# A change to a kernel

A Trainium2 kernel in raw Bass. Each change is traced through the code before it is run; then its result is given, and at the end why.

## The inputs

From the reference program:

~~~python
kernel_name = 'mk_gnn_resnorm_d2_gnn_r8_e5a633'
~~~

The reference program's inputs, by name, type and shape:

~~~text
x: float32 [6250, 256]
src: int32 [100000]
dst: int32 [100000]
L0_gnn_weight: float32 [512, 256]
L0_gnn_bias: float32 [256]
L1_gnn_W_gc: float32 [256, 256]
L1_gnn_b_gc: float32 [256]
L1_gnn_W_res: float32 [256, 256]
L1_gnn_b_res: float32 [256]
L1_gnn_Wg: float32 [256, 64]
L1_gnn_bg: float32 [64]
L1_gnn_w1: float32 [64, 256, 512]
L1_gnn_b1: float32 [64, 512]
L1_gnn_w2: float32 [64, 512, 256]
L1_gnn_b2: float32 [64, 256]
L1_gnn_gamma: float32 [256]
L1_gnn_beta: float32 [256]
~~~

## The kernel

This version passes the check below. Parts that the changes do not touch are left out, as marked.

~~~python
from contextlib import ExitStack
import concourse.bass as bass
from concourse import mybir
F32 = mybir.dt.float32
BF16 = mybir.dt.bfloat16
I32 = mybir.dt.int32
I16 = mybir.dt.int16
U8 = mybir.dt.uint8
F16 = mybir.dt.float16
U32 = mybir.dt.uint32
ALU = mybir.AluOpType
ACT = mybir.ActivationFunctionType
AX = mybir.AxisListType.X
P = 128
QUAD = 4
# ... lines 16 to 18 left out
WINS = GROUP // QUAD
SPAN = 16
PANELS = P // SPAN
SPLIT = 25
TABS = 3
# ... lines 24 to 41 left out
def wait_count(eng, sem, count):
    if not isinstance(count, int) or count > 0:
        eng.wait_ge(sem, count)
def dense_plan():
    first, tile = [], 0
    for m, n in PANEL_TILES:
        first.append(tile)
        tile += m * n
    groups, used = [], [0, 0, 0]
    for counts in GROUP_PANELS:
        units, slot = [], 0
        for kind, n in enumerate(counts):
            m = PANEL_TILES[kind][0]
            for _ in range(0, n, max(1, QUAD // m)):
                for u in range(max(1, m // QUAD)):
                    t = first[kind] + m * used[kind] + QUAD * u
# ... lines 58 to 78 left out
def gnn_kernel(nc, x, src, dst, w0, bias0, w_gc, b_gc, w_res, b_res, w_gate, b_gate,
               w1, b1, w2, b2, gamma, beta, out):
    N, D = x.shape
    EDGES = src.shape[0]
    NE, _, H = w1.shape
    DC = D // P
# ... lines 85 to 96 left out
    CODES = SPAN * NT
# ... lines 98 to 106 left out
    first_unit, first_panel, first_code = [], [], []
    u = p = 0
    for units in units_at:
        first_unit.append(u)
        first_panel.append(p)
        u += len(units)
        p += sum(last for unit in units for _, _, _, _, last in unit[2])
    NU, NPAN = u, p
    panels_by = [PANELS * (w + 1) for w in range(ND)]
    assert NU * QUAD == TD and NPAN == PANELS * ND
# ... lines 117 to 121 left out
    for L in range(2):
# ... lines 123 to 125 left out
        for st in range(ST + 1):
# ... lines 127 to 143 left out
    YROWS = 2 * NT * P
    TURNS = -(-NT // 4)
    SLOTS = NE * CAP
    MAXBLK = NE + ASSIGN // P
    BL = -(-(MAXBLK + 8) // 8) * 8
    h_d = nc.dram_tensor("h_scratch", (NT * P, D), F32).ap()
    x2_d = nc.dram_tensor("x2_scratch", (NT * P, D), F32).ap()
    y_d = nc.dram_tensor("y_scratch", (YROWS, D), F32).ap()
    y01_d = nc.dram_tensor("y01_scratch", (NT * P, D), F32).ap()
    slot_d = nc.dram_tensor("slot_scratch", (SLOTS + P, 1), I32).ap()
    with ExitStack() as ctx:
        def sb(name, shape, dt):
            return ctx.enter_context(nc.sbuf_tensor(name, shape, dt))
        def sem(name):
            return ctx.enter_context(nc.semaphore(name))
        acc = sb("acc", [P, DC, ACCW], F32)
        X = sb("X", [P, NT, D], F32)
        Y = sb("Y", [P, NT, D], F32)
        idx_t = sb("idx_t", [P, ET], I32)
        rel_t = sb("rel_t", [P, ET - TD], BF16)
        code_t = sb("code_t", [P, TD], F32)
        codes3 = sb("codes", [P, 3, CODES], BF16)
        iota_code = sb("iota_code", [P, CODES], F16)
        far_t = sb("far_t", [P, ET], I16)
        lohi_t = sb("lohi_t", [P, 4, ET], U8)
        win_row = sb("win_row", [1, NWIN - QROW0 + NPAN], I32)
        gath = sb("gath", [P, 2, GROUP, D], F32)
        onehot = sb("onehot", [P, 2, GROUP, WIN], F32)
        oh_lo = sb("oh_lo", [P, TABS, 2, 4, P], BF16)
        oh_hi = sb("oh_hi", [P, TABS, 2, 4, NT], BF16)
        xT = sb("xT", [P, DC, P], F32)
        w0_s = sb("w0_s", [P, 2 * DC, D], F32)
        wg_s = sb("wg_s", [P, DC, NE], F32)
        ident = sb("ident", [P, P], F32)
        iota_lo = sb("iota_lo", [P, P], BF16)
        iota_hi = sb("iota_hi", [P, NT], BF16)
        bias_s = sb("bias_s", [P, D], F32)
        bias2_s = sb("bias2_s", [P, D], F32)
        ys = bias2_s
        zero_s = sb("zero_s", [P, D // 2], F32)
        bg_s = sb("bg_s", [P, NE], F32)
        rdeg = sb("rdeg", [P, 6, NT], F32)
        DEG_IN, DEG_OUT, R_IN, RS_IN, RS_OUT, TMP = range(6)
        flag_s = sb("flag_s", [1, 1], I32)
        small = sb("small", [P, 8], F32)
        ones_f = sb("ones_f", [P, P], F32)
        blk_n = sb("blk_n", [1, 1], I32)
        banks = [ctx.enter_context(nc.psum_tensor(f"bank{i}", [P, 512], F32)) for i in range(8)]
# ... lines 192 to 199 stand in the diff
            w0_s[:, DC:2 * DC, :].rearrange("p c n -> p (c n)")[:, 0:CODES // 2].bitcast(BF16)]
        RC = len(codes)
        cols = CH * ROW
        srcI, dstI = (yflat[:, k * cols:(k + 1) * cols].bitcast(I32) for k in range(2))
        srcF, dstF = (yflat[:, k * cols:(k + 1) * cols] for k in range(2, 4))
        srcT, dstT, relT, maskT, hiT, tmpT, srcN, dstN = (
            yflat[:, 4 * cols + k * ET:4 * cols + (k + 1) * ET] for k in range(8))
        rows = yflat[0:1, 4 * cols + 8 * ET:]
        half_min, row_min = rows[:, 0:2 * NWIN], rows[:, 2 * NWIN:3 * NWIN]
        pair_min = rows[:, 3 * NWIN:3 * NWIN + PANEL_TILES[0][1]]
        base_row = rows[:, 3 * NWIN + QUAD * 4:3 * NWIN + QUAD * 4 + ET]
        assert 4 * cols + 8 * ET + 3 * NWIN + QUAD * 4 + ET <= NT * D
        wmin = small[:, 0:2 * CH]
        gflat = gath[:, :, :, :].rearrange("p a k d -> p (a k d)")
        aflat = acc[:, :, :].rearrange("p c n -> p (c n)")
        at = [0]
        def carve(flat, n, pattern=None, dt=F32, **dims):
            a = flat[:, at[0]:at[0] + n]
            at[0] += n
            if dt is not F32:
                a = a.bitcast(dt)
            return a.rearrange(pattern, **dims) if pattern else a
        sums_s = carve(gflat, 2 * D, "p (b c n) -> p b c n", b=2, c=DC)
        blk_e, blk_s, blk_new = (gflat[0:1, 2 * D + k * BL:2 * D + (k + 1) * BL].bitcast(I32) for k in range(3))
        assert 3 * BL <= 2 * D + 2 * D
        x2_s = carve(gflat, 2 * D, "p (b d) -> p b d", b=2)
        junk = carve(gflat, 2 * D, "p (b d) -> p b d", b=2)
        stats = carve(gflat, 6 * NT, "p (t s) -> p t s", s=6)
        row_t = carve(gflat, 8 * NT, "p (k t) -> p k t", k=8)
        SS, RN, SUM, DIFF, VAR, RSTD, NMR, T0 = range(8)
        assert at[0] <= 2 * GROUP * D
        chunk_stats = carve(gflat, DC * TURNS * 6, "p (c u s) -> p c u s", c=DC, s=6)
        col_stat = carve(gflat, 2 * DC, "p (c s) -> p c s", c=DC)
        gamma_c, beta_c, root_c, scale_c, shift_c = (carve(gflat, DC) for _ in range(5))
        row_eps = carve(gflat, 1)
        row_stat = carve(gflat, 2 * NT, "p (t s) -> p t s", s=2)
        PAIR = 2 * 2 * D
        assert at[0] <= 2 * GROUP * D - PAIR
        slot_flat = [onehot[:, h, :, :].rearrange("p k w -> p (k w)") for h in range(2)] + [
            w0_s[:, :, :].rearrange("p c n -> p (c n)"), gflat[:, 2 * GROUP * D - PAIR:2 * GROUP * D]]
        y01_s = [f.rearrange("p (w t d) -> p w t d", w=2, t=2) for f in slot_flat]
        x2T = junk.rearrange("p b (c n) -> p b c n", c=DC)
        at[0] = 4 * D + 2 * D
        G = SEVEN
        logit = carve(gflat, G * NE, "p (t e) -> p t e", t=G)
        top8 = carve(gflat, 8 * G, "p (t e) -> p t e", t=G)
        top8i = carve(gflat, 8 * G, "p (t e) -> p t e", t=G, dt=U32)
        top2f = carve(gflat, 2 * G)
        both = carve(gflat, G * NE // 2, "p (t e) -> p t e", t=G, dt=BF16)
        before = carve(gflat, NE // 2, dt=BF16)
# ... lines 250 to 255 left out
        pick = oh_lo[:, :, :, :, :].rearrange("p a s t n -> p (a s t n)").bitcast(F32)[:, 0:2 * G * NE] \
# ... lines 257 to 315 left out
        evac_done = sem("evac_done")
# ... lines 317 to 325 left out
        acc_step = sem("acc_step")
# ... lines 327 to 364 left out
        rank_mm = sem("rank_mm")
        slots_ready = sem("slots_ready")
        route_step = sem("route_step")
        slots_stored = [sem(f"slots_stored{b}") for b in range(2)]
        route_const = sem("route_const")
        blk_mm = sem("blk_mm")
        blk_step = sem("blk_step")
        blocks_ready = sem("blocks_ready")
        bid_full = [sem(f"bid_full{b}") for b in range(2)]
        w1_full = [sem(f"w1_full{b}") for b in range(2)]
        w2_full = [sem(f"w2_full{b}") for b in range(2)]
        gid_step = sem("gid_step")
        xg_full = [sem(f"xg_full{b}") for b in range(2)]
        xg_turned = sem("xg_turned")
        xgT_ready = sem("xgT_ready")
        b1_turned = sem("b1_turned")
        b1T_ready = sem("b1T_ready")
        mm1_done = sem("mm1_done")
        gelu_done = sem("gelu_done")
        mm2_done = sem("mm2_done")
        yo_ready = sem("yo_ready")
        yo_stored = [sem(f"yo_stored{b}") for b in range(2)]
        y_full = [sem(f"y_full{k}") for k in range(PAIR_SLOTS)]
        ya_added = sem("ya_added")
        yb_added = sem("yb_added")
        last_in = sem("last_in")
        y_turned = sem("y_turned")
        yT_kept = sem("yT_kept")
        col_step = sem("col_step")
        col_root = sem("col_root")
        affine_done = sem("affine_done")
        rows_summed = sem("rows_summed")
        rows_known = sem("rows_known")
        rows_rooted = sem("rows_rooted")
        norm_known = sem("norm_known")
        out_ready = sem("out_ready")
        out_stored = sem("out_stored")
        def spaced_wait(eng, s, count):
            if isinstance(count, int):
                wait_count(eng, s, count)
            else:
                eng.wait_ge(s, count)
                eng.sem_inc(spacer, 1)
        def parts(tiles):
            if isinstance(tiles[-1], int) and tiles[-1] == NT - 1:
                return [(0, 2, P, 0), (2, 2, P, 1), (4, 2, P, 2), (6, 1, LAST, 3)]
            return [(0, 2, P, 0), (2, 2, P, 1), (4, 3, P, 2)]
        turn_units = [(i, min(4, NT - i)) for i in range(0, NT, 4)]
# ... lines 413 to 418 stand in the diff
            return d[ds(first, n * rows), :].rearrange("(t p) d -> p t d", p=rows)
        def bcast(vec, n=P):
            return vec.rearrange("(a n) -> a n", a=1).to_broadcast([n, vec.shape[0]])
        def load_w2(eng, e, b, cond=None):
            eng.dma_start(w2_s[:, b, :, :], w2[ds(e, 1), :, :].rearrange(
                "a (c p) d -> p (a c) d", p=P), cond=cond).then_inc(w2_full[b], 16)
            eng.dma_start(b2_s[:, b, :], b2[ds(e, 1), :].to_broadcast([P, D]), cond=cond
                         ).then_inc(w2_full[b], 16)
        def weights_of(eng, blk):
            e = eng.value_load(blk_e[0:1, ds(blk, 1)], min_val=0, max_val=NE - 1)
            return e, eng.value_load(blk_new[0:1, ds(blk, 1)], min_val=0, max_val=1) > 0
        block = ctx.enter_context(nc.Block())
        @block.sync
        def _(sp):
            n_full = FULL - (CH - 1) * P
            for vec, t, loaded in ((src, srcI, src_in), (dst, dstI, dst_in)):
                tv = t.rearrange("p (c e) -> p c e", c=CH)
                sp.dma_start(tv[:, 0:CH - 1, :], vec[0:(CH - 1) * P * ROW].rearrange(
                    "(c p e) -> p c e", p=P, e=ROW)).then_inc(loaded, 16)
            sp.wait_ge(pads_set, 2)
            for vec, t, loaded in ((src, srcI, src_in), (dst, dstI, dst_in)):
                tv = t.rearrange("p (c e) -> p c e", c=CH)
                sp.dma_start(tv[0:n_full, CH - 1, :], vec[(CH - 1) * P * ROW:FULL * ROW]
                             .rearrange("(p e) -> p e", e=ROW)).then_inc(loaded, 16)
                sp.dma_start(tv[n_full:n_full + 1, CH - 1, 0:REST],
                             vec[FULL * ROW:EDGES].rearrange("(p e) -> p e", p=1)
                             ).then_inc(loaded, 16)
            sp.wait_ge(fill_set, 2)
            sp.dma_start(slot_d.rearrange("(p s) a -> p (s a)", p=P), fill).then_inc(slots_cleared, 16)
            def load_x(k, n):
                sp.dma_start(X[:, SEVEN * k:SEVEN * k + n, :], tile_rows(x, P * SEVEN * k, n, P)).then_inc(x_in[k], 16)
            w0v = w0.rearrange("(c p) n -> p c n", p=P)
            load_x(0, SEVEN)
            sp.dma_start(w0_s[:, 0:DC, :], w0v[:, 0:DC, :]).then_inc(weights_in, 16)
            sp.dma_start(bias_s[:, :], bcast(bias0)).then_inc(weights_in, 16)
            sp.dma_start(wg_s[:, :, :], w_gate.rearrange("(c p) n -> p c n", p=P)).then_inc(weights_in, 16)
            sp.dma_start(bg_s[:, :], bcast(b_gate)).then_inc(weights_in, 16)
            for k in range(1, SEVEN - 1):
                load_x(k, SEVEN)
            load_x(SEVEN - 1, SEVEN - 1)
            sp.dma_start(X[0:LAST, NT - 1, :], x[P * (NT - 1):N, :]).then_inc(x_in[SEVEN - 1], 16)
            def store_ys(L):
                for i in range(NT):
                    sp.wait_ge(prep_done, NT * L + i + 1)
                    sp.dma_start(y01_d[P * i:P * (i + 1), :], ys[:, :]).then_inc(ys_stored, 16)
            def load_back(L):
                sp.wait_ge(ys_stored, 16 * NT * (L + 1))
                sp.wait_ge(dense_done, ND * (L + 1))
# ... lines 467 to 478 left out
            def store_h(_, tiles):
                for first, n, _, k in parts(tiles):
                    sp.wait_ge(h_ready, tiles[first] + n)
                    sp.dma_start(tile_rows(h_d, P * tiles[first], n, P), Y[:, ds(tiles[first], n), :]
# ... lines 483 to 498 left out
            def load_ids(blk, b):
                first = sp.value_load(blk_s[0:1, ds(blk, 1)], min_val=0, max_val=SLOTS)
                sp.dma_start(bids_all[:, ds(blk, 1)], slot_d[ds(first, P), :]).then_inc(bid_full[b], 16)
            def load_w1(e, b, cond=None):
                sp.dma_start(w1_s[:, b, :, :], w1[ds(e, 1), :, :].rearrange(
                    "a (c p) h -> p (a c) h", p=P), cond=cond).then_inc(w1_full[b], 16)
                sp.dma_start(b1r_s[0:HC, b, :], b1[ds(e, 1), :].rearrange(
# ... lines 506 to 633 left out
                                bounds_check=SLOTS - 1, oob_is_err=False).then_inc(slots_stored[b], 16)
            in_pairs(pool, NG7, store_slots)
            pool.wait_ge(blocks_ready, 1)
            pool.wait_ge(x2_stored, 16 * NT)
            pairs = pool.value_load(blk_n[0:1, 0:1], min_val=2, max_val=(BL - 8) // 2)
            pool.wait_ge(y_cleared, 16 * NT)
            def gather_rows(blk, b):
                spaced_wait(pool, gid_step, 3 * (blk + 1))
                pool.indirect_dma_start(
                    out=xg_s[:, b, :], out_offset=None, in_=x2_d,
                    in_offset=bass.IndirectOffsetOnAxis(ap=gid_s[:, b:b + 1], axis=0)).then_inc(xg_full[b], 16)
            for b in range(2):
                gather_rows(b, b)
            pool.wait_ge(xg_turned, 1)
            gather_rows(2, 0)
            def blocks(j):
                for b in range(2):
                    blk = 2 * j + b
                    spaced_wait(pool, xg_turned, blk + 2)
                    gather_rows(blk + 3, 1 - b)
                    spaced_wait(pool, yo_ready, blk + 1)
                    pool.indirect_dma_start(
                        out=y_d, in_=yo_s[:, b, :], in_offset=None,
                        out_offset=bass.IndirectOffsetOnAxis(ap=bids_s[:, b:b + 1], axis=0),
                        bounds_check=ASSIGN - 1, oob_is_err=False).then_inc(yo_stored[b], 16)
            with pool.Fori(0, pairs) as j:
                blocks(j)
        @block.scalar
        def _(act):
            for n, t in enumerate((srcT, srcT, dstT, dstT)):
                c = n % CH
                m = P if c < CH - 1 else LASTROWS
                act.wait_ge(tabs_turned, n + 1)
                act.activation(t[:, c * ROW:c * ROW + QUAD * m].rearrange("p (q h) -> p q h", h=QUAD),
                               banks[4 + n][:, :].rearrange("p (h q) -> p q h", h=QUAD)[:, 0:m, :],
                               ACT.Copy).then_inc(tabs_done, 1)
            def turned_x(L, i):
                act.wait_ge(x_turned, NT * L + i + 1)
                act.activation(xT[:, :, :], TB[:, 0:D].rearrange("p (c n) -> p c n", c=DC),
                               ACT.Copy).then_inc(xT_ready, 1)
            def keep_panels(st):
                n = first_panel[st]
                code = QUAD * first_unit[st]
                for w, _, unit_parts in units_at[st]:
                    for slot, _, tiles, _, last in unit_parts:
                        code += tiles
                        if last:
                            act.wait_ge(code_done, code)
# ... lines 682 to 689 stand in the diff
                if st < NT:
                    act.dma_start(y_d[2 * P * st:2 * P * (st + 1), :].rearrange("(p r) (a d) -> p (r a) d", p=P, a=2),
                                  zero_s[:, :].unsqueeze(1).to_broadcast([P, 4, D // 2])).then_inc(y_cleared, 16)
                keep_panels(st)
                if st < NT:
                    turned_x(0, st)
                    act.wait_ge(prep_mm, st + 1)
                    wait_count(act, ys_stored, 16 * st)
                    act.activation(ys[:, :], MB[:, 0:D], ACT.Copy).then_inc(prep_done, 1)
            act.wait_ge(deg_ready, 1)
            act.activation(rdeg[:, RS_IN, :], rdeg[:, R_IN, :], ACT.Sqrt)
            act.activation(rdeg[:, RS_OUT, :], rdeg[:, TMP, :], ACT.Sqrt).then_inc(sqrt_done, 1)
            act.wait_ge(sums_final, 1)
            def stage_first(i):
                spaced_wait(act, sums_mm, i - 1)
                act.activation(sums_s[:, 0, :, :], acc[:, :, ds(P * i, P)], ACT.Copy
                               ).then_inc(sums_staged[0], 1)
            def square(_, tiles):
                if len(tiles) == 2:
                    stage_first(tiles[0] + 2)
                for b, i in enumerate(tiles):
                    spaced_wait(act, squares, i - 1)
                    spaced_wait(act, sums_used, i + 1)
                    act.activation(junk[:, b, :], Y[:, ds(i, 1), :].rearrange("p a d -> p (a d)"), ACT.Square,
                                   accum_out=row_t[:, SS, ds(i, 1)]).then_inc(squares, 1)
            def squares_of(s, groups):
                n = G * len(groups)
                for q in range(0, n, 2):
                    square(q, [2 * G * s + t for t in (q, q + 1) if t < n])
                spaced_wait(act, squares, 2 * G * s + n)
                act.activation(row_t[:, RN, ds(2 * G * s, n)], row_t[:, SS, ds(2 * G * s, n)], ACT.Sqrt
                               ).then_inc(norms_done, 1)
            stage_first(0)
            in_pairs(act, NG7, squares_of)
            act.wait_ge(rsqrt_asked, 1)
            act.activation(row_t[:, RSTD, :], row_t[:, VAR, :], ACT.Sqrt).then_inc(sqrt_done, 1)
            def scale_h(group, tiles):
                for b, i in enumerate(tiles):
                    spaced_wait(act, x1_ready, i + 1)
                    act.activation(Y[:, ds(i, 1), :].rearrange("p a d -> p (a d)"), X[:, ds(i, 1), :].rearrange("p a d -> p (a d)"), ACT.Copy,
                                   scale=rdeg[:, RS_OUT, ds(i, 1)]).then_inc(h_ready, 1)
            in_sevens(act, NT, scale_h)
            for i in range(NT):
                turned_x(1, i)
            def stage_sums(tiles):
                for b, i in enumerate(tiles):
                    spaced_wait(act, sums_mm, NT + i - 1)
                    act.activation(sums_s[:, b, :, :], acc[:, :, ds(P * i, P)], ACT.Copy
                                   ).then_inc(sums_staged[b], 1)
            def keep_x2(tiles):
                for b, i in enumerate(tiles):
                    act.wait_ge(x2_turned, i + 1)
                    act.activation(x2T[:, b, :, :], banks[2 + b][:, 0:D].rearrange("p (c n) -> p c n", c=DC),
                                   ACT.Copy).then_inc(x2T_ready, 1)
                for b, i in enumerate(tiles):
                    spaced_wait(act, x2_ready, i + 1)
                    act.activation(Y[:, ds(i, 1), :].rearrange("p a d -> p (a d)"), x2_s[:, b, :], ACT.Copy
# ... lines 747 to 780 left out
            for u, (i, n) in enumerate(turn_units):
                act.wait_ge(y_turned, u + 1)
                for c in range(DC):
                    last = act.activation(yT[:, c, P * i:P * i + tokens(i, n)],
                                          banks[2 * (u % 4) + c][:, 0:tokens(i, n)], ACT.Copy)
# ... lines 786 to 819 left out
        def _(pe):
# ... lines 821 to 836 left out
            pe.matmul(banks[3][:, 0:ET - 512], ones_f[0:1, :], base_row[:, 512:ET], start=True, stop=True
                      ).then_inc(base_spread, 1)
            pe.wait_ge(tabs_made, 4)
            pe.matmul(banks[1][0:1, 0:1], small[:, 5:6], ones_f[:, 0:1], start=True, stop=True
                      ).then_inc(flag_summed, 1)
            pe.wait_ge(win_set, 1)
            pe.wait_ge(tabs_done, 2 * CH)
            pe.wait_ge(weights_in, 4 * 16)
            def sums(L, st):
                g = ST * L + st
                half = st % 2
                pe.wait_ge(onehot_ready, g + 1)
                if st >= 2:
                    pe.wait_ge(acc_step, acc_sparse[L][st - 2])
                for k in range(GROUP):
                    q, t = k // QUAD, k % QUAD
                    pe.wait_ge(gath_full[half * GROUP + k], 16 * (g // 2 + 1))
                    for c in range(DC):
                        last = pe.matmul(WINB[half][:, (q * DC + c) * WIN:(q * DC + c + 1) * WIN],
                                         gath[:, half, k, c * P:(c + 1) * P], onehot[:, half, k, :],
                                         start=(t == 0 and c == 0), stop=(t == QUAD - 1), skip_group_check=True)
                    if k % 2 == 1:
                        last.then_inc(pairs_done, 1)
            def degrees(e):
                b = e % TABS
                for t in range(QUAD):
                    for s in range(2):
                        last = pe.matmul(HISTB[s], oh_lo[:, b, s, t, :], oh_hi[:, b, s, t, :],
                                         start=(e + s + t == 0), stop=(e == HU - 1 and t == QUAD - 1),
                                         skip_group_check=True)
                last.then_inc(hist_done, 1)
            def dense(L, st, a, b):
                w, lo, hi = slices_at[st]
                for j in range(max(a, lo), min(b, hi)):
                    c, h = j // NT, j % NT
                    if j == 0:
                        pe.wait_ge(evac_done, 2 * (NPAN * L + panels_by[w]))
                        if w > 1:
                            pe.wait_ge(acc_step, acc_dense[L][w - 2])
                        if L == 0 and w == 0:
                            for k in range(SEVEN):
                                pe.wait_ge(x_in[k], 16 if k < SEVEN - 1 else 32)
                    last = pe.matmul(DB[w % 2][:, c * P:(c + 1) * P], X[:, h, c * P:(c + 1) * P], panel[:, w % 2, h, :],
                                     start=(h == 0), stop=(h == NT - 1))
                    if j == SLICES - 1:
                        last.then_inc(dense_done, 1)
            def build(L, n, p, e, part):
                _, offset, tiles, first, last_part = part
# ... lines 885 to 900 stand in the diff
                    pe.wait_ge(x_in[i // SEVEN], 32 if i == NT - SEVEN else 16)
                wait_count(pe, prep_done, NT * L + i)
                for c in range(DC):
                    last = pe.transpose(TB[:, c * P:(c + 1) * P], X[:, i, c * P:(c + 1) * P], ident[:, :])
                last.then_inc(x_turned, 1)
            def prep(L, i):
                pe.wait_ge(xT_ready, NT * L + i + 1)
                for c in range(DC):
                    last = pe.matmul(MB[:, 0:D], xT[:, c, :], w0_s[:, c, :], start=(c == 0), stop=(c == DC - 1))
                last.then_inc(prep_mm, 1)
            def step(L, st):
                e = hist_first[st] if L == 0 else HU + first_unit[st]
                if L == 0:
                    pe.wait_ge(hist_ready, e + 1)
                    degrees(e)
                    e += 1
                n = TD * L + QUAD * first_unit[st]
                p = NPAN * L + first_panel[st]
                lo, hi = slices_at[st][1:]
                chunks = 1 + sum(len(unit[2]) for unit in units_at[st])
                k = 1
                dense(L, st, lo, lo + (hi - lo) // chunks)
                for _, _, unit_parts in units_at[st]:
                    pe.wait_ge(hist_ready, e + 1)
                    for part in unit_parts:
                        build(L, n, p, e, part)
                        p += part[4]
                        dense(L, st, lo + (hi - lo) * k // chunks, lo + (hi - lo) * (k + 1) // chunks)
                        k += 1
                    if L == 0:
                        degrees(e)
                    n += QUAD
                    e += 1
                if st < NT:
                    turn_x(L, st)
                if L == 0:
                    pe.wait_ge(hist_ready, e + 1)
                    degrees(e)
                sums(L, st)
                if st < NT:
                    prep(L, st)
            for st in range(ST):
                step(0, st)
            def far_sums(L):
                pe.wait_ge(acc_step, acc_final[L])
                beyond = pe.value_load(flag_s[0:1, 0:1], min_val=0, max_val=ET * P)
                with pe.If(beyond > 0):
                    with pe.Fori(0, ET) as t:
# ... lines 949 to 1103 left out
        def _(dve):
# ... lines 1105 to 1157 left out
            v.tensor_scalar(maskT[:, 0:TD], relT[:, 0:TD], float(SPAN), None, ALU.is_ge)
            link(v.tensor_scalar(maskT[:, TD:ET], relT[:, TD:ET], float(WIN), None, ALU.is_ge))
            link(v.tensor_copy(tmpT[:, 0:TD], hiT[:, 0:TD].bitcast(I32)))
            link(v.scalar_tensor_tensor(code_t[:, :], tmpT[:, 0:TD], float(SPAN), relT[:, 0:TD], ALU.mult, ALU.add))
# ... lines 1162 to 1187 left out
            def degree_one_hots(e, t):
                wait_count(dve, hist_done, e - TABS + 1)
                for s in range(2):
                    for o, io, w, part in ((oh_lo, iota_lo, P, 0), (oh_hi, iota_hi, NT, 1)):
                        last = v.tensor_tensor(
                            o[:, e % TABS, s, :, :], io[:, :].unsqueeze(1).to_broadcast([P, QUAD, w]),
                            lohi_t[:, 2 * s + part, t:t + QUAD].unsqueeze(2).to_broadcast([P, QUAD, w]),
                            ALU.is_equal)
                last.then_inc(hist_ready, 1)
            def src_one_hots(u, t):
                e = HU + u
                if u < TABS:
                    dve.wait_ge(hist_done, HU)
                else:
                    dve.wait_ge(code_done, TD + QUAD * (u - TABS + 1))
                v.tensor_tensor(oh_lo[:, e % TABS, 0, :, :], iota_lo[:, :].unsqueeze(1).to_broadcast([P, QUAD, P]),
                                lohi_t[:, 0, t:t + QUAD].unsqueeze(2).to_broadcast([P, QUAD, P]), ALU.is_equal
                                ).then_inc(hist_ready, 1)
            def code_one_hots(L, u, t):
                for k in range(QUAD):
                    n = TD * L + QUAD * u + k
                    wait_count(dve, code_done, n + 1 - RC)
                    v.tensor_scalar(codes[n % RC], iota_code[:, :], code_t[:, t + k:t + k + 1], None, ALU.is_equal
                                    ).then_inc(code_ready, 1)
            added = [0]
            def add_windows(L, st):
                dve.wait_ge(pairs_done, GROUP // 2 * (ST * L + st + 1))
                first = [dve.value_load(win_row[0:1, WINS * st + q:WINS * st + q + 1], min_val=0, max_val=N - 1)
                         for q in range(WINS)]
                for q in range(WINS):
                    dve.wait_ge(acc_step, added[0])
                    a = acc[:, :, bass.ds(first[q], WIN)]
                    v.tensor_tensor(a, a, WINB[st % 2][:, q * DC * WIN:(q + 1) * DC * WIN].rearrange(
                        "p (c w) -> p c w", c=DC), ALU.add).then_inc(acc_step, 1)
                    added[0] += 1
            def panel_row(t):
                at_row = NWIN - QROW0
                for m, n in PANEL_TILES:
                    if t < m * n:
                        return at_row + t // m
                    t -= m * n
                    at_row += n
            def first_tile(w, slot):
                return [t + part[1] for t, unit_parts in groups[w] for part in unit_parts
                        if part[0] == slot and part[3]][0]
            def add_panels(L, st):
                rows = [panel_row(first_tile(w, slot)) for w, slot in panel_adds(st)]
                first = [dve.value_load(win_row[0:1, r:r + 1], min_val=0, max_val=N - 1) for r in rows]
                for (w, slot), at_dst in zip(panel_adds(st), first):
                    dve.wait_ge(dense_done, ND * L + w + 1)
                    dve.wait_ge(acc_step, added[0])
                    a = acc[:, :, bass.ds(at_dst, SPAN)]
# ... lines 1240 to 1252 stand in the diff
                e = hist_first[st]
                u = first_unit[st]
                degree_one_hots(e, TD + GROUP * st)
                for _, t, _ in units_at[st][0:1]:
                    code_one_hots(0, u, t)
                one_hots(0, st)
                for _, t, _ in units_at[st][0:1]:
                    degree_one_hots(e + 1, t)
                if st > 0:
                    add_windows(0, st - 1)
                add_panels(0, st)
                for _, t, _ in units_at[st][1:]:
                    code_one_hots(0, u + 1, t)
                    degree_one_hots(e + 2, t)
                degree_one_hots(e + 1 + len(units_at[st]), TD + GROUP * st + QUAD)
            added[0] += 1
            for st in range(ST):
                step0(st)
            add_windows(0, ST - 1)
            def far_windows(L):
                dve.wait_ge(acc_step, acc_final[L])
                beyond = dve.value_load(flag_s[0:1, 0:1], min_val=0, max_val=ET * P)
                with dve.If(beyond > 0):
                    dve.wait_ge(far_const, L + 1)
                    with dve.Fori(0, ET) as t:
                        v.tensor_copy(far_idx, idx_t[:, bass.ds(t, 1)])
                        v.tensor_copy(far_dst, far_t[:, bass.ds(t, 1)]).then_inc(far_step[L], 1)
                        spaced_wait(dve, far_step[L], (NFAR + 1) * t + 1)
                        dve.sem_inc(far_taken[L], 1)
                        with dve.Fori(0, NFAR) as w:
                            v.tensor_scalar(far_onehot, iota_far, far_dst, None, ALU.is_equal
                                            ).then_inc(far_ready[L], 1)
                            dve.wait_ge(far_mm[L], NFAR * t + w + 1)
                            v.tensor_scalar(far_dst, far_dst, float(-FARW), None, ALU.add)
                            for c in range(DC):
                                a = acc[:, c, bass.ds(FARW * w, FARW)]
                                last = v.tensor_tensor(a, a, WINB[c][:, 0:FARW], ALU.add)
                            last.then_inc(far_step[L], 1)
                            spaced_wait(dve, far_step[L], (NFAR + 1) * t + w + 2)
                dve.sem_inc(sums_final, 1)
            far_windows(0)
            dve.wait_ge(hist_done, HU)
            v.tensor_scalar(rdeg[:, DEG_IN, :], HISTB[1], 1.0, None, ALU.max)
            link(v.tensor_scalar(rdeg[:, DEG_OUT, :], HISTB[0], 1.0, None, ALU.max))
            v.reciprocal(rdeg[:, R_IN, :], rdeg[:, DEG_IN, :])
            link(v.reciprocal(rdeg[:, TMP, :], rdeg[:, DEG_OUT, :]))
            dve.sem_inc(deg_ready, 1)
            dve.wait_ge(y_back, 16 * SEVEN)
# ... lines 1301 to 1314 left out
                    v.bn_stats(stats[:, ds(i, 1), :].rearrange("p a s -> p (a s)"),
                               X[:, ds(i, 1), :].rearrange("p a d -> p (a d)")).then_inc(stats_done, 1)
            def norms(s, n):
                spaced_wait(dve, norms_done, s + 1)
                rn = row_t[:, RN, ds(2 * G * s, n)]
                v.reciprocal(rn, rn).then_inc(norms_ready, 1)
                spaced_wait(dve, norms_ready, s + 1)
            def combine_and_finish(s, groups):
                n = G * len(groups)
                for q in range(0, n, 2):
                    combine(q, [2 * G * s + t for t in (q, q + 1) if t < n])
                    if not (isinstance(s, int) and s == 0):
                        if q == 0:
                            norms(s - 1, 2 * G)
                        residual([2 * G * (s - 1) + q, 2 * G * (s - 1) + q + 1])
            in_pairs(dve, NG7, combine_and_finish)
            left = NG7 // 2
            for i in range(2 * G * (left - 1) + G + 1, 2 * G * left, 2):
                residual([i, i + 1])
            norms(left, G)
            residual(list(range(2 * G * left, NT)))
            dve.wait_ge(stats_done, NT)
            def row_norm(roots):
                me, ve, mo, vo = (stats[:, :, k] for k in (1, 2, 4, 5))
                v.tensor_tensor(row_t[:, SUM, :], me, mo, ALU.add)
                v.tensor_tensor(row_t[:, VAR, :], ve, vo, ALU.add)
                link(v.tensor_tensor(row_t[:, DIFF, :], me, mo, ALU.subtract))
                link(v.tensor_tensor(row_t[:, DIFF, :], row_t[:, DIFF, :], row_t[:, DIFF, :], ALU.mult))
                link(v.scalar_tensor_tensor(row_t[:, VAR, :], row_t[:, DIFF, :], D / 4.0, row_t[:, VAR, :],
                                            ALU.mult, ALU.add))
                link(v.tensor_scalar(row_t[:, VAR, :], row_t[:, VAR, :], 1.0 / D, LN_EPS, ALU.mult, ALU.add))
                dve.sem_inc(rsqrt_asked, 1)
                dve.wait_ge(sqrt_done, roots)
                link(v.reciprocal(row_t[:, RSTD, :], row_t[:, RSTD, :]))
                link(v.scalar_tensor_tensor(row_t[:, NMR, :], row_t[:, SUM, :], -0.5, row_t[:, RSTD, :],
                                            ALU.mult, ALU.mult))
            row_norm(2)
            def norm_x(_, tiles):
                for b, i in enumerate(tiles):
                    xi = X[:, ds(i, 1), :].rearrange("p a d -> p (a d)")
                    v.tensor_scalar(xi, xi, row_t[:, RSTD, ds(i, 1)], row_t[:, NMR, ds(i, 1)], ALU.mult, ALU.add
                                    ).then_inc(x1_ready, 1)
            in_sevens(dve, NT, norm_x)
            dve.wait_ge(bias1_in, 32)
            link(v.tensor_tensor(bias_s[:, :], bias_s[:, :], bias2_s[:, :], ALU.add))
            def add_bias(i):
                dve.wait_ge(prep_mm, NT + i + 1)
                dve.wait_ge(ys_stored, 16 * (NT + i))
                v.tensor_tensor(ys[:, :], MB[:, 0:D], bias_s[:, :], ALU.add).then_inc(prep_done, 1)
# ... lines 1364 to 1369 stand in the diff
                    if k == 0:
                        one_hots(1, st)
                        if st > 0:
                            add_windows(1, st - 1)
                            if st <= NT:
                                add_bias(st - 1)
                        else:
                            for j in range(4):
                                dve.wait_ge(h_stored[j], 16 * (NG7 if j < 3 else 1))
                        add_panels(1, st)
# ... lines 1380 to 1386 stand in the diff
                    add_panels(1, st)
            dve.wait_ge(sums_mm, NT)
            added[0] += 1
            for st in range(ST):
                step1(st)
            add_windows(1, ST - 1)
            far_windows(1)
            dve.wait_ge(route_const, 10)
            dve.wait_ge(y_back, 32 * SEVEN)
            STEPS = 13
            def make_x2(tiles):
                for b, i in enumerate(tiles):
                    dve.wait_ge(sums_mm, NT + i + 1)
                    wait_count(dve, x2_turned, i - 1)
                    wait_count(dve, x2_kept, i - 1)
                    v.scalar_tensor_tensor(x2_s[:, b, :], banks[b][:, 0:D], rdeg[:, RS_IN, ds(i, 1)],
                                           Y[:, ds(i, 1), :].rearrange("p a d -> p (a d)"), ALU.mult, ALU.add
                                           ).then_inc(x2_ready, 1)
            def step(g, n, ins, spaced=False):
                ins.then_inc(route_step, 1)
                (spaced_wait if spaced else wait_count)(dve, route_step, STEPS * g + n)
            def choose(g, half):
                dve.wait_ge(logit_mm, G * (g + 1))
                step(g, 1, v.tensor_tensor(
                    logit, banks[4 + half][:, 0:G * NE].rearrange("p (t e) -> p t e", t=G),
                    bg_s[:, :].unsqueeze(1).to_broadcast([P, G, NE]), ALU.add), spaced=True)
                for t in range(G):
                    last = v.max(top8[:, t, :], logit[:, t, :])
                step(g, 2, last, spaced=True)
                for t in range(G):
                    last = v.max_index(top8i[:, t, :], top8[:, t, :], logit[:, t, :])
                step(g, 3, last)
            def mark(g):
                step(g, 4, v.tensor_copy(top2f.rearrange("p (t k) -> p t k", k=2), top8i[:, :, 0:2]))
                step(g, 5, v.tensor_tensor(pick.rearrange("p t k e -> p (t k) e"),
                                           iota_e.unsqueeze(1).to_broadcast([P, 2 * G, NE]),
                                           top2f.unsqueeze(2).to_broadcast([P, 2 * G, NE]), ALU.is_equal))
                v.tensor_copy(vals_t[:, ds(G * g, G), :], top8[:, :, 0:2])
                if isinstance(g, int) and g == NG7 - 1:
                    v.tensor_tensor(both[:, 0:G - 1, :], pick[:, 0:G - 1, 0, :], pick[:, 0:G - 1, 1, :], ALU.add)
                    step(g, 6, v.memset(both[:, G - 1, :], 0.0))
                    step(g, 7, v.tensor_tensor(both[0:LAST, G - 1, :], pick[0:LAST, G - 1, 0, :],
                                               pick[0:LAST, G - 1, 1, :], ALU.add))
                else:
                    dve.sem_inc(route_step, 1)
                    step(g, 7, v.tensor_tensor(both, pick[:, :, 0, :], pick[:, :, 1, :], ALU.add))
                dve.sem_inc(both_ready, 1)
            def place(s, g, half):
# ... lines 1435 to 1629 left out
~~~

## The check

Each version is built for the chip and then run in the instruction-level simulator with its race detector on. The run must end, and the outputs must be finite and agree with the reference within bounds. A version can fail by a data race, a semaphore race, a deadlock, NaN or inf, wrong values, a read of memory that it has not written, or a refusal by the build. The simulator fills memory that was never written with NaN and refuses most reads of bytes that still belong to an earlier tile.

## Change 1, to the kernel above

~~~diff
--- before.py
+++ after.py
@@ -192,8 +192,8 @@
         WINB = banks[0:2]
         HISTB = [banks[2][:, NT * k:NT * (k + 1)] for k in range(2)]
         TB, MB = banks[3][:, 0:D], banks[3][:, D:2 * D]
-        DB = banks[4:6]
-        BB = banks[6:8]
+        DB = [banks[4][:, DC * P * k:DC * P * (k + 1)] for k in range(2)]
+        BB = [[banks[k] for k in ks] for ks in ((6, 7, 5), (6, 7, 5, 2))]
         yflat = Y[:, :, :].rearrange("p t d -> p (t d)")
         panel = yflat.rearrange("p (b h n) -> p b h n", b=2, h=NT)
         codes = [codes3[:, k, :] for k in range(3)] + [
@@ -413,6 +413,8 @@
         pair_units = [(i, min(2, NT - i)) for i in range(0, NT, 2)]
         bank_units = [(i, min(BANK_ROWS, NT - i)) for i in range(0, NT, BANK_ROWS)]
         norm_groups = [bank_units[u:u + NORM_BANKS] for u in range(0, len(bank_units), NORM_BANKS)]
+        def half_bank(L, p, k):
+            return BB[L][(2 * p + k) % len(BB[L])]
         def tokens(i, n):
             return min(N - P * i, P * n)
         def tile_rows(d, first, n, rows):
@@ -682,8 +684,8 @@
                             wait_count(act, dense_done, w - 1)
                             for k, (h0, h1) in enumerate(HALVES):
                                 act.activation(panel[:, w % 2, h0:h1, SPAN * slot:SPAN * (slot + 1)],
-                                               BB[k][:, 0:SPAN * (h1 - h0)].rearrange("p (h n) -> p h n", n=SPAN),
-                                               ACT.Copy).then_inc(evac_done, 1)
+                                               half_bank(0, n, k)[:, 0:SPAN * (h1 - h0)]
+                                               .rearrange("p (h n) -> p h n", n=SPAN), ACT.Copy).then_inc(evac_done, 1)
                             n += 1
             act.wait_ge(fill_set, 2)
             for st in range(ST):
@@ -885,16 +887,17 @@
                 for k in range(tiles):
                     t = offset + k
                     pe.wait_ge(code_ready, n + t + 1)
-                    if k == 0 and first and p > 0:
-                        pe.wait_ge(evac_done, 2 * p - 1)
+                    halves_free = [max(2 * p + h + 1 - len(BB[L]), 2 * NPAN * L) for h in range(2)]
+                    if k == 0 and first:
+                        wait_count(pe, evac_done, halves_free[0])
                     start, stop = first and k == 0, last_part and k == tiles - 1
                     code = codes[(n + t) % RC]
                     (a0, a1), (b0, b1) = HALVES
-                    pe.matmul(BB[0][:, 0:SPAN * (a1 - a0)], oh_lo[:, e % TABS, 0, t, :], code[:, SPAN * a0:SPAN * a1],
+                    pe.matmul(half_bank(L, p, 0)[:, 0:SPAN * (a1 - a0)], oh_lo[:, e % TABS, 0, t, :], code[:, SPAN * a0:SPAN * a1],
                               start=start, stop=stop)
-                    if k == 0 and first and p > 0:
-                        pe.wait_ge(evac_done, 2 * p)
-                    pe.matmul(BB[1][:, 0:SPAN * (b1 - b0)], oh_lo[:, e % TABS, 0, t, :], code[:, SPAN * b0:SPAN * b1],
+                    if k == 0 and first:
+                        wait_count(pe, evac_done, halves_free[1])
+                    pe.matmul(half_bank(L, p, 1)[:, 0:SPAN * (b1 - b0)], oh_lo[:, e % TABS, 0, t, :], code[:, SPAN * b0:SPAN * b1],
                               start=start, stop=stop).then_inc(code_done, 1)
             def turn_x(L, i):
                 if L == 0 and i % SEVEN == 0:
@@ -1240,13 +1243,13 @@
                     v.tensor_tensor(a, a, DB[w % 2][:, 0:DC * P].rearrange("p (c n) -> p c n", c=DC)
                                     [:, :, SPAN * slot:SPAN * (slot + 1)], ALU.add).then_inc(acc_step, 1)
                     added[0] += 1
-            def keep_panel(L, w, part, code):
+            def keep_panel(L, w, part, code, p):
                 dve.wait_ge(code_done, code)
                 wait_count(dve, dense_done, ND * L + w - 1)
                 slot = part[0]
                 for k, (h0, h1) in enumerate(HALVES):
                     v.tensor_tensor(panel[:, w % 2, h0:h1, SPAN * slot:SPAN * (slot + 1)],
-                                    BB[k][:, 0:SPAN * (h1 - h0)].rearrange("p (h n) -> p h n", n=SPAN),
+                                    half_bank(L, p, k)[:, 0:SPAN * (h1 - h0)].rearrange("p (h n) -> p h n", n=SPAN),
                                     rdeg[:, RS_OUT, h0:h1].unsqueeze(2).to_broadcast([P, h1 - h0, SPAN]),
                                     ALU.mult).then_inc(evac_done, 1)
             def step0(st):
@@ -1364,6 +1367,7 @@
             def step1(st):
                 u = first_unit[st]
                 code = TD + QUAD * u
+                p = NPAN + first_panel[st]
                 for k, (w, t, unit_parts) in enumerate(units_at[st]):
                     src_one_hots(u + k, t)
                     code_one_hots(1, u + k, t)
@@ -1380,7 +1384,8 @@
                     for part in unit_parts:
                         code += part[2]
                         if part[4]:
-                            keep_panel(1, w, part, code)
+                            keep_panel(1, w, part, code, p)
+                            p += 1
                 if not units_at[st]:
                     one_hots(1, st)
                     add_windows(1, st - 1)
~~~

### Trace

1. The diff in order, without judgement.
- `DB` goes from `banks[4:6]` to two column ranges of `banks[4]`. `BB` goes from banks 6, 7 to lists: (6, 7, 5) for layer 0 and (6, 7, 5, 2) for layer 1.
- `half_bank(L, p, k)` is new and picks `BB[L][(2 * p + k) % len(BB[L])]`.
- ACT `keep_panels` reads `half_bank(0, n, k)` and still increments `evac_done`.
- PE `build` has new `evac_done` thresholds `halves_free` and writes `half_bank(L, p, 0)` and `half_bank(L, p, 1)`.
- DVE `keep_panel` takes `p` and reads `half_bank(L, p, k)`.
- `step1` starts `p` at `NPAN + first_panel[st]`, passes it on and adds one per kept panel.

2. Shapes of `DB`. `TB, MB` fill bank 3 as `0:D` and `D:2 * D`, and DC = D // P. `make_x2` and `turned_x` agree with D = 256, DC = 2. Then `DB[0]` is columns 0:256 and `DB[1]` 256:512 of bank 4, exactly 512 fp32. The matmul's `DB[w % 2][:, c * P:(c + 1) * P]` and the read `DB[w % 2][:, 0:DC * P]` both stay inside their halves. Extent and operand legality hold.

3. Does the `build` rotation free each bank correctly in layer 0? Panel 0 uses halves 0, 1: banks 6, 7; thresholds max(0+0+1-3, 0) = 0 and 0, and `wait_count` skips zero. Panel 1 uses halves 2, 3: banks 5, 6; thresholds 0 and 1, and evacuation 1 is half 0, which was bank 6. Panel 2 uses halves 4, 5: banks 7, 5; thresholds 2 and 3, covering half 1 (bank 7) and half 2 (bank 5). In general half g waits for g - 2 evacuations, which is exactly half g - 3 finished. The last panel, p = NPAN-1, waits 2·NPAN-4 and 2·NPAN-3, by the same rule.

4. Layer 1. At p = NPAN both thresholds are max(2·NPAN - 3 + h, 2·NPAN) = 2·NPAN, so every layer 0 half has been read by ACT. At p = NPAN+1 the thresholds are max(2·NPAN-1, 2·NPAN) and 2·NPAN. These halves have indices 2·NPAN+2 and +3, not yet used in layer 1. At p = NPAN+2 they are 2·NPAN+1 and 2·NPAN+2, the halves four earlier. The count again matches the ring.
Could the mixed ACT and DVE increments of `evac_done` confuse a wait? DVE's first one follows `code_done` of layer 1, which PE gives only after it passed 2·NPAN. Closed by that wait.

5. Do producer and readers name the same bank? PE passes `p = NPAN * L + first_panel[st]` and adds `part[4]`. ACT starts `n = first_panel[st]` and adds one when `last`. DVE starts `p = NPAN + first_panel[st]` before the unit loop and adds one when `part[4]`. All three advance at the same event. A panel spanning several units keeps one p, hence one pair of banks, and `start` appears only on its first tile. No other `first_mm` of the layer steps targets bank 5 now, so its partial sum survives.

6. Bank 2 in layer 1. It held `HISTB`. DVE reads it in `v.tensor_scalar(rdeg[:, DEG_IN, :], HISTB[1], ...)`, then `link`, and only much later issues `code_one_hots(1, ...)`. PE waits `code_ready, n + t + 1` before any layer 1 build matmul, so the histogram is read before bank 2 is overwritten. After layer 1, the `banks[2 + b]` transposes belong to x2, whose inputs DVE makes after all `step1` calls. PE lines for that are left out, though the data dependence through `x2_ready` fits. Bank 5's early use in the table turn is covered by `pe.wait_ge(tabs_done, 2 * CH)`.

7. Can removing old waits expose the panel buffer or a code tile? ACT still waits `dense_done, w - 1` and code tiles still wait `code_done`. PE now waits less, so no new cycle of waits appears.

8. Accumulation in the shared bank 4. Dense w runs c = 0 over h, then c = 1, then w + 1 follows on the same PE queue. `start=(h == 0)` of the next group clears the bits of the whole bank, as the Trainium skill's PSUM page states, but not data. The earlier groups already received their last matmul, since j is monotone. Finished sums stay readable, so values are not lost this way.

9. Are DVE reads of one half of bank 4 kept apart from PE writes to the other? PE, at j == 0 of window w, waits:
`pe.wait_ge(evac_done, 2 * (NPAN * L + panels_by[w]))` and `if w > 1: pe.wait_ge(acc_step, acc_dense[L][w - 2])`.
DVE, in `add_panels`, waits `dense_done, ND * L + w + 1` and then reads `DB[w % 2]`.
Take w = 0 and 1. PE finishes dense 0 and `dense_done` becomes 1. DVE may read columns 0:256 of bank 4. For w = 1 the condition `w > 1` is false, so PE needs only the panels of window 1 evacuated, by ACT in layer 0. It then writes columns 256:512. Neither wait mentions the adds of window 0.
Take w = 2: PE waits for the adds of window 0, not for those of window 1, so it writes 0:256 while DVE may read 256:512. The last window, ND-1, waits for ND-3 and leaves ND-2 open.

10. Could other waits supply the missing order? In `step`, `dense(L, st, lo, ...)` comes near the front. Before it in layer 0 is only `degrees(e)`, whose one-hots DVE issues at the top of `step0`, ahead of `add_panels(0, st)`. `sums(L, st)` waits `acc_sparse[L][st - 2]`, which reaches back only to older adds. The final `degrees` of step st does come after `add_panels(0, st)`, so order across steps exists in layer 0, but not within one step. So if `panel_adds(st)` names window w while `slices_at[st]` serves w + 1, PE and DVE meet in bank 4. Both schedules are in left-out lines, so the exact step is not shown. The two-deep `w - 2` threshold is meant for exactly such overlap.

11. Does disjoint columns help? The PSUM page says any two engines on one bank and quadrant collide even at different columns, and must be guarded by bank. Both accesses cover 128 partitions, hence all quadrants. Before the change the two windows lay in banks 4 and 5, so the `w - 2` wait sufficed. Bank 3 shows the stricter handling: `turn_x` waits `prep_done` before it writes `TB`, beside `MB`.

12. Weighing. The `BB` ring, the panel indices, bank 2 reuse and the accumulate bits all close. What stays open is `DB` packed in one bank with a free condition two windows back. It would surface as a PSUM bank conflict between a dense matmul and an `add_panels` read, with finite values and no hang. The remaining doubt is the hidden slice plan, which might separate the two. The forecast is a race of the bank-conflict kind.

Verdict before the run: it fails with a data race (chance of passing: 35 in 100).

### Result

The version failed with a data race.

~~~text
PsumBankConflict: PSUM bank conflict (core 0): DVE READ(bank4) and the earlier PE WRITE(bank4) both use PSUM bank 4, partitions 0-31, and nothing orders them: the earlier instruction is PE instruction #717 and engine DVE is only synchronized with PE instructions through #687.
Prior Instruction I-7787 :  PE Matmult out=[dt.float32@bank4_set+256:[[512, 128], [1, 128]]] in=[dt.float32@Y_set+7680:[[12544, 128], [1, 128]], dt.float32@X_set+2816:[[12544, 128], [1, 128]]] start_tensor_calc=False stop_tensor_calc=False tile_size=(128, 128) tile_position=(0, 0) 
Current Instruction I-18578 : DVE TensorTensor out=[dt.float32@acc_set:R[DVE_tmp_18581][[12768, 128], [6384, 2], [1, 16]]] in=[dt.float32@acc_set:R[DVE_tmp_18581][[12768, 128], [6384, 2], [1, 16]], dt.float32@bank4_set:[[512, 128], [128, 2], [1, 16]]] op=AluOpType.add  update:S[acc_step]++1
~~~

## Why change 1 failed

Another version passed the same check. Against the failing version:

~~~diff
--- before.py
+++ after.py
@@ -192,8 +192,8 @@
         WINB = banks[0:2]
         HISTB = [banks[2][:, NT * k:NT * (k + 1)] for k in range(2)]
         TB, MB = banks[3][:, 0:D], banks[3][:, D:2 * D]
-        DB = [banks[4][:, DC * P * k:DC * P * (k + 1)] for k in range(2)]
-        BB = [[banks[k] for k in ks] for ks in ((6, 7, 5), (6, 7, 5, 2))]
+        DB = banks[4:6]
+        BB = [[banks[k] for k in ks] for ks in ((6, 7), (6, 7, 2))]
         yflat = Y[:, :, :].rearrange("p t d -> p (t d)")
         panel = yflat.rearrange("p (b h n) -> p b h n", b=2, h=NT)
         codes = [codes3[:, k, :] for k in range(3)] + [
~~~

Rule, from the PSUM skill page and the message: two engines on one bank and quadrant must be ordered, even at disjoint columns.

`DB = [banks[4][:, DC * P * k:DC * P * (k + 1)] for k in range(2)]` puts consecutive dense windows in one bank. DVE's add of an even window waits `dense_done, ND * L + w + 1`. PE signals that at `j == SLICES - 1` and goes on. For the next window it waits only for panels (`evac_done`) and, `if w > 1`, for `acc_dense[L][w - 2]`, which is the adds two windows back.

The message shows this. I-7787 writes `bank4_set+256`, the odd half. `X_set+2816` is 11 · 256 and `Y_set+7680` is 6272 + 11 · 128, so it is slice h = 11, c = 0 of panel buffer 1. I-18578 reads `bank4_set` from column 0, the even half. DVE is synchronized through PE #687, and the write is #717. The layer and exact window are not shown.

`DB = banks[4:6]` gives neighbouring windows separate banks, for which the `w - 2` wait is enough. This is a cure. Bank 5 therefore has to leave `BB`, giving `((6, 7), (6, 7, 2))`, and `halves_free` follows through `len(BB[L])`.

A chip could be harmed whenever the two accesses overlap in time: the page reports `PSUM_COLLISION`, status 1004, and mostly wrong data in colliding reads. This kernel was not run on one.

The trace in hindsight. The forecast was right, and by the real cause. Step 9 decided it, with step 11 supplying the rule.

Step 7 is false: "PE now waits less". At p = NPAN the first half waited for 2·NPAN - 1 before and now waits for 2·NPAN, one more. Those are all layer 0 evacuations, so no cycle follows.

Step 10 is false in "but not within one step". With a second unit, `degree_one_hots(e + 2, t)` follows `add_panels(0, st)`, and PE waits `hist_ready, e + 1` before that unit, so the later dense slices of the step are ordered.

Step 10 left the overlap to the unprinted `panel_adds` and `slices_at`; the result settles that it occurs. Step 6 partly rested on left-out PE lines. The near version's pass supports reuse of bank 2 in layer 1; the three-bank ring of layer 0 was not run to the end.

To carry over. When a double buffer in PSUM is packed into column halves of one bank, check that the producer's free wait covers the consumer of the other half, because a wait two windows back protects only buffers in separate banks or quadrants.
